# A change to a kernel

A Trainium2 kernel in Tile. Each change is traced through the code before it is run; then its result is given, and at the end why.

## The inputs

From the reference program:

~~~python
kernel_name = 'mk_gnn_preln_d2_gnn_r8_570a43'
~~~

The reference program's inputs, by name, type and shape:

~~~text
x: float32 [6250, 160]
src: int32 [100000]
dst: int32 [100000]
edge_attr_16: float32 [100000, 16]
edge_attr_4: float32 [100000, 4]
node_vec1: float32 [6250, 1]
L0_gnn_wm000: float32 [64, 1, 64]
L0_gnn_wm011: float32 [64, 1, 32]
L0_gnn_wm101: float32 [32, 1, 32]
L0_gnn_wm110: float32 [32, 1, 64]
L0_gnn_lm0: float32 [64, 64]
L0_gnn_lm1: float32 [32, 32]
L0_gnn_wu000: float32 [64, 64, 64]
L0_gnn_wu011: float32 [64, 32, 32]
L0_gnn_wu101: float32 [32, 64, 32]
L0_gnn_wu110: float32 [32, 32, 64]
L0_gnn_lu0: float32 [64, 64]
L0_gnn_lu1: float32 [32, 32]
L1_gnn_W_ss: float32 [64, 64]
L1_gnn_W_sv: float32 [64, 32]
L1_gnn_W_vs: float32 [32, 32]
L1_gnn_W_vv: float32 [32, 64]
L1_gnn_W_rad: float32 [160, 16]
L1_gnn_b_rad: float32 [160]
L1_gnn_L_s: float32 [64, 64]
L1_gnn_L_v: float32 [32, 32]
~~~

## The kernel

This version passes the check below. Parts that the changes do not touch are left out, as marked.

~~~python
import itertools
import math
from contextlib import ExitStack, nullcontext
import numpy as np
import concourse.bass as bass
import concourse.tile as tile
from concourse import mybir
from concourse.ap import dram_disjoint_views
from concourse.masks import make_identity
from concourse._compat import with_exitstack
F32 = mybir.dt.float32
I32 = mybir.dt.int32
# ... lines 13 to 15 left out
OP = mybir.AluOpType
PSUM = bass.MemoryType.PSUM
DRAM = bass.MemoryType.DRAM
P = 128
M0, M1 = 64, 32
V = 3 * M1
F = M0 + V
NT = 3
GB = 6
NTAB = 4
AHEAD = 3
WT = 12
BW = 25
# ... lines 29 to 35 stand in the diff
def pad_row(n):
    return n + P
@with_exitstack
def gnn_kernel(ctx: ExitStack, tc: tile.TileContext, a: dict, out: bass.AP):
    nc = tc.nc
    x = a["x"]
    N = x.shape[0]
    ET = a["src"].shape[1]
    E = ET * P
    T1W = F + M1 + 3 * M0
    oC1, oS1, oB1 = 0, M1, M1 + F
    ROWS = -(-(N + P + 1) // P) * P
# ... lines 48 to 55 stand in the diff
    agg = [dram.tile([ROWS, F], F32, name=f"wagg{j}") for j in range(2)]
    ident = const.tile([P, P], F32, name="ident")
    make_identity(nc, ident)
    zero = const.tile([P, 644], F32, name="zero")
    nc.gpsimd.memset(zero, 0.0)
    def weight(pool, name, scales=()):
        src = a[name]
        t = pool.tile(list(src.shape), F32, name="w_" + name)
        nc.scalar.dma_start(t, src)
        for lo, hi, s in scales:
            nc.vector.tensor_scalar_mul(t[:, lo:hi], t[:, lo:hi], s)
# ... lines 67 to 76 stand in the diff
        return t
    def iota(name, pattern, base, step, dtype=F32, pool=const):
        t = pool.tile([P] + [c for _, c in pattern], dtype, name=name)
        nc.gpsimd.iota(t, pattern=pattern, base=base, channel_multiplier=step,
                       allow_small_or_imprecise_dtypes=True)
# ... lines 82 to 88 stand in the diff
    nc.scalar.dma_start(pair_i, a["pairs"].to_broadcast([P, NP]))
    rel = const.tile([P, ET], F32, name="rel")
# ... lines 91 to 102 stand in the diff
        nc.vector.tensor_scalar_mul(r, src_f, 1.0 / BW)
        nc.vector.tensor_copy(q_i, r)
        nc.vector.tensor_copy(qb, q_i)
        nc.vector.scalar_tensor_tensor(r, qb, -float(BW), src_f, op0=OP.mult, op1=OP.add)
        nc.vector.tensor_single_scalar(r2, r, 0.0, op=OP.is_lt)
        nc.vector.tensor_sub(qb, qb, r2)
        nc.vector.tensor_single_scalar(r2, r, float(BW), op=OP.is_ge)
        nc.vector.tensor_add(qb, qb, r2)
        nc.vector.tensor_copy(q_i, qb)
        EP = -(-ET // 8) * 8
# ... lines 113 to 116 left out
        for j, (op, v) in enumerate(((OP.arith_shift_right, 4), (OP.bitwise_and, 15))):
            nc.vector.tensor_single_scalar(dig, q_i, v, op=op)
            nc.vector.tensor_copy(digb[:, :ET], dig)
            o = cp.tile([P, EP // 8, 16, 8], BF16, name="dig0") if j == 0 else \
                cp.tile([P, 16, EP // 8, 8], BF16, name="dig1")
# ... lines 122 to 131 left out
        nc.vector.tensor_reduce(same_t, ident.rearrange("p (h t) -> p t h", t=8), mybir.AxisListType.X, OP.add)
        same_h = cp.tile([P, 16], F32, name="same_h")
        nc.vector.tensor_reduce(same_h, idv, mybir.AxisListType.X, OP.add)
        cm = cp.tile([P, 16, 8], F32, name="cm")
# ... lines 136 to 142 stand in the diff
        cd = dram.tile([1, NBIN], F32, name="cd")
        nc.sync.dma_start(cd.rearrange("o (h l) -> (o h) l", h=16), cs)
        counts = cp.tile([P, NBIN], F32, name="counts")
        nc.sync.dma_start(counts, cd.to_broadcast([P, NBIN]))
# ... lines 147 to 149 left out
        nc.vector.tensor_tensor_scan(incl, counts, zb, 0.0, op0=OP.add, op1=OP.add)
        nc.vector.tensor_sub(start_f, incl, counts)
        nc.vector.tensor_copy(start_i, start_f[0:1])
        base_f = cp.tile([P, NW], F32, name="base_f")
# ... lines 154 to 166 stand in the diff
                                base_f[:, :ET // WT, None].to_broadcast([P, ET // WT, WT]), op=OP.subtract)
        if full < ET:
            nc.vector.tensor_scalar_sub(rel[:, full:], dst_f[:, full:], base_f[:, NW - 1:NW])
        nc.vector.tensor_tensor(r.rearrange("p (w t) -> p w t", t=WP), dst_f.rearrange("p (w t) -> p w t", t=WP),
# ... lines 171 to 177 stand in the diff
        nc.vector.tensor_sub(near[:, :NW - 2], base_f[:, 2:], base_f[:, :NW - 2])
        nc.vector.tensor_single_scalar(near[:, :NW - 2], near[:, :NW - 2], float(P), op=OP.is_lt)
        nc.vector.tensor_single_scalar(zb[:, :NB], counts[:, :NB], float(CAP), op=OP.is_gt)
        tot = cp.tile([P, 3], F32, name="tot")
        nc.vector.tensor_reduce(tot[:, 0:1], bad, mybir.AxisListType.X, OP.add)
        nc.vector.tensor_reduce(tot[:, 1:2], near[:, :NW - 2], mybir.AxisListType.X, OP.add)
# ... lines 184 to 224 stand in the diff
        w = flat.shape[1]
# ... lines 226 to 280 stand in the diff
            big = s.enter_context(tc.tile_pool(name="sb", bufs=2))
            pool = s.enter_context(tc.tile_pool(name="se", bufs=3))
            deep = s.enter_context(tc.tile_pool(name="sd", bufs=8))
            pc = s.enter_context(tc.tile_pool(name="spc", bufs=4, space=PSUM))
            pm = s.enter_context(tc.tile_pool(name="spm", bufs=2, space=PSUM))
# ... lines 286 to 305 left out
            G = 2 * WP
            CB = 4 * G
            blk = None
            for t0 in range(0, ET, G):
# ... lines 310 to 335 stand in the diff
                        j = t - t0
                        hot = deep.tile([P, NBIN], F16, name="hot")
                        nc.vector.tensor_scalar(hot, binb, qb[:, t:t + 1], None, op0=OP.is_equal)
                        rank = pc.tile([P, NBIN], F32, name="rank")
# ... lines 340 to 355 left out
    def update():
        with ExitStack() as s:
# ... lines 358 to 363 left out
            py = s.enter_context(tc.tile_pool(name="py", bufs=4, space=PSUM))
            pu = s.enter_context(tc.tile_pool(name="pu", bufs=1, space=PSUM))
            pt = s.enter_context(tc.tile_pool(name="pt", bufs=2, space=PSUM))
# ... lines 367 to 373 left out
            w1 = scaled("f1", f1)
            lu0 = scaled("flu0", c8)
            lu1 = scaled("lu1", c32)
            n0 = weight(wp, "fn0", [(0, 32, i3 * c8 * i2), (32, 96, c8 * i2)])
            n1 = weight(wp, "n1", [(0, 288, i3 * c32 * i2)])
            s1 = wp.tile([P, 28 + M1], F32, name="s1")
# ... lines 380 to 385 stand in the diff
            nc.gpsimd.iota(node, pattern=[[BW, 4], [1, 32]], base=0, channel_multiplier=0,
                           allow_small_or_imprecise_dtypes=True)
            nc.gpsimd.memset(node[:, :, BW:], -1.0)
            quad = wp.tile([P, 4, BW], F32, name="quad")
            nc.vector.tensor_copy(quad, ident.rearrange("p (b n) -> p b n", b=4)[:, :, 0:BW])
            def sums(r0, n, into):
                blocks = []
                for q in range(0, n // BW, 4):
# ... lines 394 to 396 left out
                    for b in range(nq):
                        with tc.issue_after(last[-1]) if last else nullcontext():
                            at = nc.sync.value_load(start_i[0:1, b0 + b:b0 + b + 1], min_val=0, max_val=E)
# ... lines 400 to 406 left out
                    p = pt.tile([P, 4 * P], F32, name="ptr")
# ... lines 408 to 411 left out
                    ag = pool.tile([P, 4, P], F32, name="ag", bufs=6)
# ... lines 413 to 421 left out
                for j in range(4):
                    p = pt.tile([P, 4 * P], F32, name="ptr")
                    for ag, c, nq in blocks:
                        nc.tensor.matmul(p[:, c:c + nq * BW], ag[:32 * nq, j],
                                         quad[:32 * nq, :nq].rearrange("p b n -> p (b n)"), start=True, stop=True)
                    t = two.tile([P, 4 * P], F32, name=f"a{j}")
                    nc.scalar.copy(t[:, :n], p[:, :n])
# ... lines 429 to 454 stand in the diff
                out1 = pu.tile([V, 4 * P], F32, name="out1")
                outs = (out0, out1)
                nc.tensor.matmul(out0[:M0, :n], lu0, x0[:, :n], start=True, stop=False)
                nc.tensor.matmul(out1[:, :n], lu1, x1[:, :n], start=True, stop=False)
                rounds = []
# ... lines 460 to 472 left out
                queue, xb = [], {}
                def second():
                    for pr, o, part, w in queue.pop(0):
                        k = o, part.start
                        left[k] -= 1
                        nc.tensor.matmul(outs[o][part, :n], w, pr[:, :n], start=k in fresh, stop=left[k] == 0)
                        fresh.discard(k)
                def times(one, other):
# ... lines 481 to 507 stand in the diff
                for _ in side:
                    pass
                u0 = pool.tile([P, 4 * P], F32, name="u0")
                u1 = pool.tile([V, 4 * P], F32, name="u1")
# ... lines 512 to 559 stand in the diff
    def windows():
        with ExitStack() as s:
# ... lines 562 to 564 left out
            once = s.enter_context(tc.tile_pool(name="wonce", bufs=1))
            pg = s.enter_context(tc.tile_pool(name="wpg", bufs=2, space=PSUM))
# ... lines 567 to 572 stand in the diff
                t0, nt = tiles[u]
                got[u] = gat.tile([P, NT, T1W], F32, name="wgot")
# ... lines 575 to 581 stand in the diff
            for u, (t0, nt) in enumerate(tiles):
                if u + AHEAD < len(tiles):
                    gather(u + AHEAD)
                w, first = t0 // WT, t0 % WT
# ... lines 586 to 591 left out
                q, half = t0 // GB, t0 % GB // NT
# ... lines 593 to 622 left out
                if t0 + nt - 1 == last:
                    o = pool.tile([P, F], F32, name="wo")
                    nc.scalar.copy(o, acc)
                    with tc.issue_after(wrote[-1]) if wrote else nullcontext():
                        row = nc.sync.value_load(base_i[0:1, w:w + 1], min_val=0, max_val=N - 1)
                    wrote.append(nc.sync.dma_start(agg[w % 2][bass.ds(row, P), :], o).ins)
    def last():
        with tc.tile_pool(name="fw", bufs=1) as wp, tc.tile_pool(name="f", bufs=3) as pool, \
# ... lines 631 to 653 stand in the diff
            keep = gs.enter_context(tc.tile_pool(name="gkeep", bufs=1))
            parts(const, keep)
    def parts(const, keep):
        T0W = 2 * F + M1 + 3 * M0
        T1W = F + M1 + 3 * M0
        oC0, oB0 = 2 * F, 2 * F + M1
        oC1, oB1 = F, F + M1
        NB = -(-N // P)
        NG = -(-NB // 4)
# ... lines 663 to 668 stand in the diff
        def weight(name, scales=()):
            src = a[name]
            t = const.tile(list(src.shape), F32, name="w_" + name)
            nc.scalar.dma_start(t, src)
            for lo, hi, s in scales:
                nc.vector.tensor_scalar_mul(t[:, lo:hi], t[:, lo:hi], s)
# ... lines 675 to 680 stand in the diff
            row = pwp.tile([P, P], F32, name="pwrow")
            for j in range(P):
# ... lines 683 to 687 left out
        groups = []
# ... lines 689 to 697 left out
        for tab, w in ((T0, T0W), (T1, T1W)):
# ... lines 699 to 701 left out
        with tc.tile_pool(name="a", bufs=2) as pool, tc.tile_pool(name="ap1", bufs=2, space=PSUM) as pt, \
                tc.tile_pool(name="ap2", bufs=2, space=PSUM) as pm:
            for g, r0, n, nb, rows in groups:
                xt = pool.tile([P, 4, F], F32, name="xt", bufs=3)
# ... lines 706 to 711 left out
                tt = pool.tile([P, 4, T0W], F32, name="tt")
                for b in range(nb):
                    c = slice(b * rows, (b + 1) * rows)
                    pp = pm.tile([P, 1024], F32, name="pp")
# ... lines 716 to 731 left out
                once = s.enter_context(tc.tile_pool(name="once", bufs=1))
# ... lines 733 to 763 left out
                        blocks[k] = ep.tile([GB * 16 + 1, CH, P], F32, name="blk")
# ... lines 765 to 809 left out
                    q = po.tile([P, NT, F + 1], F32, name="psum")
# ... lines 811 to 835 left out
            wp = s.enter_context(tc.tile_pool(name="wp", bufs=1))
# ... lines 837 to 839 left out
            py = s.enter_context(tc.tile_pool(name="py", bufs=4, space=PSUM))
            pu = s.enter_context(tc.tile_pool(name="pu", bufs=1, space=PSUM))
            pt = s.enter_context(tc.tile_pool(name="pt", bufs=2, space=PSUM))
# ... lines 843 to 857 left out
            pick = wp.tile([V, V, M1], F32, name="pick")
# ... lines 859 to 864 left out
            s0 = wp.tile([P, 62 + P], F32, name="s0")
# ... lines 866 to 887 left out
                    p = pt.tile([P, 4 * P], F32, name="ptr")
# ... lines 889 to 918 left out
                def second():
                    for pr, o, w in queue.pop(0):
                        left[o] -= 1
                        nc.tensor.matmul(outs[o][:, :cols], w, pr[:, :cols], start=False, stop=left[o] == 0)
# ... lines 923 to 937 left out
                u0 = pool.tile([M0, 4 * P], F32, name="u0")
                u1 = pool.tile([V, 4 * P], F32, name="u1")
# ... lines 940 to 942 left out
            def back(u0, u1, g, r0, n, nb, rows):
                h = hh[g]
                for b in range(nb):
                    c = slice(b * rows, (b + 1) * rows)
                    p = pt.tile([P, 4 * P], F32, name="ptr")
                    nc.tensor.transpose(p[:rows, 0:M0], u0[:, c], ident[:M0, :M0])
                    nc.tensor.transpose(p[:rows, M0:F], u1[:, c], ident[:V, :V])
                    nc.vector.tensor_add(xh[g][:rows, b], xh[g][:rows, b], p[:rows, 0:F])
                norm_relu(pool, xh[g], h, nb, rows)
                sT = transposed(pool, pt, h, nb, rows, 0, M0, "sT", "s")
                vT = transposed(pool, pt, h, nb, rows, M0, F, "vT", "s")
                tt = pool.tile([P, 4, T1W], F32, name="tt")
                for b in range(nb):
                    c = slice(b * rows, (b + 1) * rows)
                    p = pt.tile([P, 4 * P], F32, name="ptr")
                    for lo, lhs, w in ((0, sT, n0[:, 0:64]), (64, vT, n1[:, 0:96]),
                                       (160, sT, n0[:, 64:96]), (192, vT, n1[:, 96:288])):
                        nc.tensor.matmul(p[:rows, lo:lo + w.shape[1]], lhs[:, c], w, start=True, stop=True)
                    nc.scalar.copy(tt[:rows, b], p[:rows, :T1W])
                nc.sync.dma_start(rows_of(T1, r0, n, rows), tt[:rows, :nb])
# ... lines 963 to 970 left out
        ls = weight("ls", [(0, 64, c8)])
        lv = weight("lv", [(0, 96, c32)])
        edges(1)
        with tc.tile_pool(name="f", bufs=3) as pool, tc.tile_pool(name="fp1", bufs=2, space=PSUM) as pt, \
                tc.tile_pool(name="fp2", bufs=2, space=PSUM) as pm:
            for g, r0, n, nb, rows in groups:
# ... lines 977 to 980 left out
                sT = transposed(pool, pt, h, nb, rows, 0, M0, "sT", "s")
                vT = transposed(pool, pt, h, nb, rows, M0, F, "vT", "s")
                for b in range(nb):
                    c = slice(b * rows, (b + 1) * rows)
                    p = pm.tile([P, F], F32, name="pl")
                    nc.tensor.matmul(p[:rows, 0:M0], sT[:, c], ls, start=True, stop=True)
# ... lines 987 to 993 stand in the diff
        update()
        windows()
# ... lines 996 to 1074 left out
    back = np.empty_like(perm)
    back[perm] = np.arange(F)
    return np.ascontiguousarray(r.results[0]["out"][:, back])
~~~

## The check

Each version is built for the chip and then run in the instruction-level simulator with its race detector on. The run must end, and the outputs must be finite and agree with the reference within bounds. A version can fail by a data race, a semaphore race, a deadlock, NaN or inf, wrong values, a read of memory that it has not written, or a refusal by the build. The simulator fills memory that was never written with NaN and refuses most reads of bytes that still belong to an earlier tile. Tile gives a tile its slot at its first write; tiles of one tag take their slots in the order in which the code first writes them, while other ready work may be reordered; a deadlock over slots is found when the kernel is built. The race detector takes semaphore waits and drains, with what follows from them, as order. Queue order serves between TensorE's matmuls and transposes, except in the row-tile case below; on another engine it does not order a compute instruction's write after an earlier compute instruction's read, whatever the distance. It also counts as data races, when nothing orders them, two engines on one PSUM bank and 32-partition quadrant, reads included; two matmuls from different row tiles of one tiling mode into one bank and quadrant; and two Pool instructions in which different Q7 cores both read or both write the same 16 partitions, the cores being counted from each operand's start partition. A wait on an engine's compute instruction covers its earlier compute instructions. Most reads of SBUF or PSUM bytes last written under another tensor's name are refused, padding included.

## Change 1, to the kernel above

~~~diff
--- before.py
+++ after.py
@@ -29,7 +29,9 @@
 WP = 2
 NBIN = 256
 CAP = 512
-R = 125
+DW = 24
+GN = 500
+GP = 512
 NV = 16
 CW = 4
 EPS = 1e-5
@@ -48,8 +50,10 @@
     const = ctx.enter_context(tc.tile_pool(name="const", bufs=1))
     dram = ctx.enter_context(tc.tile_pool(name="dram", bufs=1, space=DRAM))
     T1 = dram.tile([ROWS, T1W], F32, name="T1")
-    T0 = dram.tile([N + BW, 5 * F], F32, name="T0s")
-    hT = dram.tile([F, N], F32, name="hT")
+    T0 = dram.tile([N + DW, 5 * F], F32, name="T0s")
+    NG = -(-N // GN)
+    hT = dram.tile([NG, F, GP], F32, name="hT")
+    hX = dram.tile([NG, 3, M0, GP], BF16, name="hX")
     xs = dram.tile([N, F], F32, name="xs")
     hs = dram.tile([N, F], F32, name="hs")
     msgs = dram.tile([E + CAP, F + 1], F32, name="msgs")
@@ -67,10 +71,10 @@
         return t
     i3, i2 = 1.0 / math.sqrt(3.0), 1.0 / math.sqrt(2.0)
     c96, c8, c32 = 1.0 / math.sqrt(96.0), 1.0 / 8.0, 1.0 / math.sqrt(32.0)
-    idx_i = {}
-    for n in ("dst", "src"):
-        idx_i[n] = const.tile([P, ET], I32, name=n + "_i")
-        nc.sync.dma_start(idx_i[n], a[n])
+    def index(pool, n):
+        t = pool.tile([P, ET], I32, name=n + "_i")
+        nc.sync.dma_start(t, a[n])
+        return t
     def edge_attr(pool):
         t = pool.tile([P, ET, 4], F32, name="attr")
         nc.sync.dma_start(t, a["attr4"])
@@ -82,7 +86,7 @@
         return t
     NW, NP = -(-ET // WT), -(-ET // WP)
     NB = N // BW
-    assert NB * BW == N and NB <= NBIN and ET % WP == 0
+    assert NB * BW == N and NB <= NBIN and ET % WP == 0 and GN % (4 * BW) == 0
     base_i = const.tile([P, NW], I32, name="base_i")
     nc.scalar.dma_start(base_i, a["heads"].to_broadcast([P, NW]))
     pair_i = const.tile([P, NP], I32, name="pair_i")
@@ -91,12 +95,13 @@
     lane = iota("lane", [[1, P]], 0, 0)
     fits_i = const.tile([1, 1], I32, name="fits_i")
     src_f = const.tile([P, ET], F32, name="src_f")
-    nc.vector.tensor_copy(src_f, idx_i["src"])
     qb = const.tile([P, ET], F32, name="qb")
     pairl = const.tile([P, NP], F32, name="pairl")
     start_f = const.tile([P, NBIN], F32, name="start_f")
     start_i = const.tile([1, NBIN], I32, name="start_i")
-    with tc.tile_pool(name="chk", bufs=1) as cp, tc.tile_pool(name="chkp", bufs=1, space=PSUM) as cpp:
+    def check(cp, cpp):
+        src_i, dst_i = index(cp, "src"), index(cp, "dst")
+        nc.vector.tensor_copy(src_f, src_i)
         q_i = cp.tile([P, ET], I32, name="q_i")
         r = cp.tile([P, ET], F32, name="r")
         r2 = cp.tile([P, ET], F32, name="r2")
@@ -136,7 +141,7 @@
         nc.vector.tensor_tensor(cm, cnt, same_t[:, None, :].to_broadcast([P, 16, 8]), op=OP.mult)
         cr = cp.tile([P, 16], F32, name="cr")
         nc.vector.tensor_reduce(cr, cm, mybir.AxisListType.X, OP.add)
-        cq = cpp.tile([16, 16], F32, name="cq")
+        cq = cpp.tile([16, 16], F32, name="cq", tag="small")
         nc.tensor.matmul(cq, same_h, cr, start=True, stop=True)
         cs = cp.tile([16, 16], F32, name="cs")
         nc.vector.tensor_copy(cs, cq)
@@ -154,13 +159,13 @@
         nc.vector.tensor_copy(base_f, base_i)
         pair_f = cp.tile([P, NP], F32, name="pair_f")
         nc.vector.tensor_copy(pair_f, pair_i)
-        five = iota("five", [[-5, BW - 1]], -5, 1, pool=cp)
+        five = iota("five", [[-5, DW - 1]], -5, 1, pool=cp)
         nc.vector.tensor_single_scalar(five, five, 0.0, op=OP.is_ge)
         node = cp.tile([P, 1], F32, name="node")
         nc.vector.tensor_reduce(node, five, mybir.AxisListType.X, OP.add)
         nc.vector.tensor_scalar_add(pairl, pair_f, node)
         dst_f = cp.tile([P, ET], F32, name="dst_f")
-        nc.vector.tensor_copy(dst_f, idx_i["dst"])
+        nc.vector.tensor_copy(dst_f, dst_i)
         full = ET // WT * WT
         nc.vector.tensor_tensor(rel[:, :full].rearrange("p (w t) -> p w t", t=WT),
                                 dst_f[:, :full].rearrange("p (w t) -> p w t", t=WT),
@@ -171,7 +176,7 @@
                                 pair_f[:, :, None].to_broadcast([P, NP, WP]), op=OP.subtract)
         bad = cp.tile([P, ET], F32, name="bad")
         nc.vector.tensor_single_scalar(bad, rel, 0.0, op=OP.is_lt)
-        for v, lim, op in ((rel, P - 1, OP.is_gt), (r, BW - 1, OP.is_gt), (r, 0, OP.is_lt)):
+        for v, lim, op in ((rel, P - 1, OP.is_gt), (r, DW - 1, OP.is_gt), (r, 0, OP.is_lt)):
             nc.vector.scalar_tensor_tensor(bad, v, float(lim), bad, op0=op, op1=OP.add)
         nc.vector.scalar_tensor_tensor(bad, dst_f, float(N), bad, op0=OP.is_lt, op1=OP.mult)
         near = cp.tile([P, NW], F32, name="near")
@@ -184,41 +189,41 @@
         nc.vector.tensor_reduce(tot[:, 2:3], zb[:, :NB], mybir.AxisListType.X, OP.add)
         one = cp.tile([P, 1], F32, name="one")
         nc.gpsimd.memset(one, 1.0)
-        fp = cpp.tile([1, 3], F32, name="fp")
+        fp = cpp.tile([1, 3], F32, name="fp", tag="small")
         nc.tensor.matmul(fp, one, tot, start=True, stop=True)
         fs = cp.tile([1, 1], F32, name="fs")
         nc.vector.tensor_reduce(fs, fp, mybir.AxisListType.X, OP.add)
         nc.vector.tensor_single_scalar(fits_i, fs, 0.0, op=OP.is_equal)
     def rows_of(t, r0, n, rows):
         return t[r0:r0 + n].rearrange("(b p) f -> p b f", p=rows)
-    def norm_relu(pool, xt, dst, nb, rows):
+    def norm_relu(pool, xt, dst, bl):
+        nb, most = len(bl), bl[0][1]
         mv = pool.tile([P, 4, 2], F32, name="mv")
         st = pool.tile([P, 4, 6], F32, name="st")
-        for b in range(nb):
+        if bl[-1][1] < most:
+            nc.gpsimd.memset(mv[:, nb - 1], 0.0)
+        for b, (_, rows) in enumerate(bl):
             nc.vector.bn_stats(st[:rows, b], xt[:rows, b])
             nc.vector.bn_aggr(mv[:rows, b], st[:rows, b])
         sd = pool.tile([P, 4], F32, name="sd")
-        nc.vector.tensor_scalar_add(sd[:rows, :nb], mv[:rows, :nb, 1], EPS)
-        nc.scalar.activation(sd[:rows, :nb], sd[:rows, :nb], AF.Sqrt)
+        nc.vector.tensor_scalar_add(sd[:most, :nb], mv[:most, :nb, 1], EPS)
+        nc.scalar.activation(sd[:most, :nb], sd[:most, :nb], AF.Sqrt)
         rs = pool.tile([P, 4], F32, name="rs")
-        nc.vector.reciprocal(rs[:rows, :nb], sd[:rows, :nb])
+        nc.vector.reciprocal(rs[:most, :nb], sd[:most, :nb])
         nm = pool.tile([P, 4], F32, name="nm")
-        nc.vector.scalar_tensor_tensor(nm[:rows, :nb], mv[:rows, :nb, 0], -1.0, rs[:rows, :nb],
+        nc.vector.scalar_tensor_tensor(nm[:most, :nb], mv[:most, :nb, 0], -1.0, rs[:most, :nb],
                                        op0=OP.mult, op1=OP.mult)
-        for b in range(nb):
+        for b, (_, rows) in enumerate(bl):
             nc.scalar.activation(dst[:rows, b], xt[:rows, b], AF.Relu,
                                  bias=nm[:rows, b:b + 1], scale=rs[:rows, b:b + 1])
-    def transposed(pool, psum, h, nb, rows, lo, hi, name, eng):
+    def transposed(pool, psum, h, bl, lo, hi, name):
         p = psum.tile([P, 4 * P], F32, name="ptr")
         w = hi - lo
-        for b in range(nb):
-            nc.tensor.transpose(p[:w, b * rows:(b + 1) * rows], h[:rows, b, lo:hi],
-                                ident[:rows, :rows])
+        for b, (c, rows) in enumerate(bl):
+            nc.tensor.transpose(p[:w, c:c + rows], h[:rows, b, lo:hi], ident[:rows, :rows])
         t = pool.tile([w, 4 * P], F32, name=name)
-        if eng == "v":
-            nc.vector.tensor_copy(t[:, :nb * rows], p[:w, :nb * rows])
-        else:
-            nc.scalar.copy(t[:, :nb * rows], p[:w, :nb * rows])
+        n = sum(bl[-1])
+        nc.scalar.copy(t[:, :n], p[:w, :n])
         return t
     def clear(tab):
         flat = tab.rearrange("(p r) f -> p (r f)", p=P)
@@ -226,55 +231,91 @@
         k = next(k for k in range(1, w) if w % k == 0 and w // k <= 640)
         nc.sync.dma_start(flat.rearrange("p (k c) -> p k c", k=k),
                           zero[:, None, :w // k].to_broadcast([P, k, w // k]))
-    groups = []
-    for r0 in range(0, N, 4 * R):
-        groups.append((r0, min(4 * R, N - r0), min(4 * R, N - r0) // R))
-    def tables():
+    def transfer(eng, tab, t, r0, n, store=False):
+        f = n // P
+        for lo, hi, rows in ((0, f, P), (f, f + 1, n - f * P)):
+            if hi > lo and rows:
+                d = rows_of(tab, r0 + lo * P, (hi - lo) * rows, rows)
+                if store:
+                    eng.dma_start(d, t[:rows, lo:hi])
+                else:
+                    eng.dma_start(t[:rows, lo:hi], d)
+    def blocks_of(n):
+        return [(c, min(P, n - c)) for c in range(0, n, P)]
+    groups = [(r0, min(GN, N - r0)) for r0 in range(0, N, GN)]
+    def tables(wp, pool, pt, pm):
         for lo in range(0, 5 * F, 400):
-            nc.scalar.dma_start(T0[N:N + BW, lo:lo + 400], zero[:BW, :400])
+            nc.scalar.dma_start(T0[N:N + DW, lo:lo + 400], zero[:DW, :400])
         for lo in range(N, ROWS, P):
             hi = min(lo + P, ROWS)
             nc.scalar.dma_start(T1[lo:hi, :], zero[:hi - lo, :T1W])
         nc.scalar.dma_start(msgs[E:E + CAP, :].rearrange("(p i) f -> p (i f)", p=P),
                             zero[:, :4 * (F + 1)])
-        with tc.tile_pool(name="aw", bufs=1) as wp, tc.tile_pool(name="a", bufs=2) as pool, \
-                tc.tile_pool(name="ap1", bufs=2, space=PSUM) as pt, \
-                tc.tile_pool(name="ap2", bufs=2, space=PSUM) as pm:
-            s0 = weight(wp, "fs0", [(0, 64, c8), (64, 160, c96)])
-            v0 = weight(wp, "fv0", [(0, 96, c32), (96, 192, c96), (192, 384, i3 * c96)])
-            stage = []
-            for i in range(2):
-                t = wp.tile([R, 22 * F + M0], F32, name=f"tt{i}")
-                nc.gpsimd.memset(t, 0.0)
-                stage.append(t)
-            for g, (r0, n, nb) in enumerate(groups):
-                xt = pool.tile([R, 4, F], F32, name="xt", bufs=3)
-                nc.sync.dma_start(xt[:, :nb], rows_of(x, r0, n, R))
-                h = pool.tile([R, 4, F], F32, name="h")
-                norm_relu(pool, xt, h, nb, R)
-                xo = pool.tile([R, 4, F], F32, name="xo")
-                nc.gpsimd.tensor_tensor(xo[:, :nb], xt[:, :nb], h[:, :nb], op=OP.add)
-                nc.sync.dma_start(rows_of(xs, r0, n, R), xo[:, :nb])
-                s = transposed(pool, pt, h, nb, R, 0, M0, "sT", "v")
-                v = transposed(pool, pt, h, nb, R, M0, F, "vT", "s")
-                nc.scalar.dma_start(hT[0:M0, r0:r0 + n], s[:, :n])
-                nc.scalar.dma_start(hT[M0:F, r0:r0 + n], v[:, :n])
-                tt = stage[g % 2]
-                tb = tt[:, :20 * F].rearrange("p (b j f) -> p b j f", b=4, j=5)
-                td = tt[:, 2 * F + M0:2 * F + M0 + 20 * F].rearrange("p (b c) -> p b c", b=4)
-                for b in range(nb):
-                    c = slice(b * R, (b + 1) * R)
-                    pp = pm.tile([P, 1024], F32, name="pp")
-                    nc.tensor.matmul(pp[:R, 0:160], s[:, c], s0, start=True, stop=True)
-                    nc.tensor.matmul(pp[:R, 512:896], v[:, c], v0, start=True, stop=True)
-                    nc.vector.tensor_copy(tb[:, b, 0:2, 0:M0], pp[:R, 0:128].rearrange("p (j f) -> p j f", j=2))
-                    nc.scalar.copy(tb[:, b, 0:2, M0:F], pp[:R, 512:704].rearrange("p (j f) -> p j f", j=2))
-                    nc.vector.tensor_copy(tb[:, b, 2:5, 0:M0], pp[:R, 704:896].rearrange("p (j f) -> p j f", j=3))
-                    nc.scalar.copy(td[:, b, 0:3 * 192].rearrange("p (k c) -> p k c", k=3)[:, :, 0:M1],
-                                   pp[:R, None, 128:160].to_broadcast([R, 3, M1]))
-                nc.sync.dma_start(rows_of(T0, r0, n, R), tt[:, :nb * 5 * F].rearrange("p (b c) -> p b c", b=nb))
-            for t in agg:
-                clear(t)
+        s0 = weight(wp, "fs0", [(0, 64, c8), (64, 160, c96)])
+        v0 = weight(wp, "fv0", [(0, 96, c32), (96, 192, c96), (192, 384, i3 * c96)])
+        stage = []
+        for i in range(3):
+            t = wp.tile([P, 22 * F + M0], F32, name=f"tt{i}")
+            nc.gpsimd.memset(t, 0.0)
+            stage.append(t)
+        starts = list(range(0, N, 4 * P))
+        xts = {}
+        def load(g):
+            xts[g] = pool.tile([P, 4, F], F32, name="xt", bufs=6)
+            transfer(nc.sync, x, xts[g], starts[g], min(4 * P, N - starts[g]))
+        for g in range(min(5, len(starts))):
+            load(g)
+        for g, r0 in enumerate(starts):
+            if g + 5 < len(starts):
+                load(g + 5)
+            n = min(4 * P, N - r0)
+            bl = blocks_of(n)
+            xt = xts.pop(g)
+            h = pool.tile([P, 4, F], F32, name="h")
+            norm_relu(pool, xt, h, bl)
+            xo = pool.tile([P, 4, F], F32, name="xo")
+            for b, (_, rows) in enumerate(bl):
+                nc.gpsimd.tensor_tensor(xo[:rows, b], xt[:rows, b], h[:rows, b], op=OP.add)
+            transfer(nc.gpsimd, xs, xo, r0, n, store=True)
+            ps = pt.tile([P, 4 * P], F32, name="ptr")
+            pv = pt.tile([P, 4 * P], F32, name="ptr")
+            for b, (c, rows) in enumerate(bl):
+                nc.tensor.transpose(ps[:M0, c:c + rows], h[:rows, b, 0:M0], ident[:rows, :rows])
+                nc.tensor.transpose(pv[:V, c:c + rows], h[:rows, b, M0:F], ident[:rows, :rows])
+            s = pool.tile([M0, 4 * P], F32, name="sT")
+            v = pool.tile([V, 4 * P], F32, name="vT")
+            nc.vector.tensor_copy(s[:, :n], ps[:M0, :n])
+            nc.scalar.copy(v[:, :n], pv[:V, :n])
+            parts = [pool.tile([M0, 4 * P], BF16, name=f"s{j}") for j in range(3)]
+            rest = pool.tile([M0, 4 * P], F32, name="rest")
+            nc.scalar.copy(parts[0][:, :n], ps[:M0, :n])
+            nc.gpsimd.tensor_tensor(rest[:, :n], s[:, :n], parts[0][:, :n], op=OP.subtract)
+            nc.gpsimd.tensor_copy(parts[1][:, :n], rest[:, :n])
+            nc.gpsimd.tensor_tensor(parts[2][:, :n], rest[:, :n], parts[1][:, :n], op=OP.subtract)
+            cut = min(GN - r0 % GN, n)
+            for lo, hi in ((0, cut), (cut, n)):
+                if hi > lo:
+                    q, c = divmod(r0 + lo, GN)
+                    nc.scalar.dma_start(hT[q, 0:M0, c:c + hi - lo], s[:, lo:hi])
+                    nc.scalar.dma_start(hT[q, M0:F, c:c + hi - lo], v[:, lo:hi])
+                    for j in range(3):
+                        nc.gpsimd.dma_start(hX[q, j, :, c:c + hi - lo], parts[j][:, lo:hi])
+            tt = stage[g % 3]
+            tb = tt[:, :20 * F].rearrange("p (b j f) -> p b j f", b=4, j=5)
+            td = tt[:, 2 * F + M0:2 * F + M0 + 20 * F].rearrange("p (b c) -> p b c", b=4)
+            for b, (c, rows) in enumerate(bl):
+                pp = pm.tile([P, 1024], F32, name="pp")
+                nc.tensor.matmul(pp[:rows, 0:160], s[:, c:c + rows], s0, start=True, stop=True)
+                nc.tensor.matmul(pp[:rows, 512:896], v[:, c:c + rows], v0, start=True, stop=True)
+                nc.vector.tensor_copy(tb[:rows, b, 0:2, 0:M0], pp[:rows, 0:128].rearrange("p (j f) -> p j f", j=2))
+                nc.scalar.copy(td[:rows, b, 0:3 * 192].rearrange("p (k c) -> p k c", k=3)[:, :, 0:M1],
+                               pp[:rows, None, 128:160].to_broadcast([rows, 3, M1]))
+                nc.vector.tensor_copy(tb[:rows, b, 2:5, 0:M0],
+                                      pp[:rows, 704:896].rearrange("p (j f) -> p j f", j=3))
+                nc.scalar.copy(tb[:rows, b, 0:2, M0:F], pp[:rows, 512:704].rearrange("p (j f) -> p j f", j=2))
+            transfer(nc.sync, T0, tt[:, :20 * F].rearrange("p (b c) -> p b c", b=4), r0, n, store=True)
+        for t in agg:
+            clear(t)
     def scatter():
         with ExitStack() as s:
             wp = s.enter_context(tc.tile_pool(name="sw", bufs=1))
@@ -310,26 +351,26 @@
                 nt = min(G, ET - t0)
                 if t0 % CB == 0:
                     nb = min(CB, ET - t0) * P
-                    dstb = big.tile([5 * BW, CB * P], I32, name="dstb")
-                    nc.sync.dma_start(dstb[:, :nb], a["dstrow"][0:1, t0 * P:t0 * P + nb].to_broadcast([5 * BW, nb]))
-                    attb = big.tile([5 * BW, CB * P], F32, name="attb")
+                    dstb = big.tile([5 * DW, CB * P], I32, name="dstb")
+                    nc.sync.dma_start(dstb[:, :nb], a["dstrow"][0:1, t0 * P:t0 * P + nb].to_broadcast([5 * DW, nb]))
+                    attb = big.tile([5 * DW, CB * P], F32, name="attb")
                     nc.sync.dma_start(attb[:, :nb], a["attr5"][None, :, t0 * P:t0 * P + nb]
-                                      .to_broadcast([BW, 5, nb]))
+                                      .to_broadcast([DW, 5, nb]))
                 pr = pm.tile([P, G, 256], F32, name="pmsg")
                 rec = pool.tile([P, G, F + 1], F32, name="rec")
                 pos = pool.tile([P, G], F32, name="pos")
                 for w in range(t0 // WP, (t0 + nt) // WP):
-                    tw = pool.tile([5 * BW, F], F32, name="tw", bufs=6)
+                    tw = pool.tile([5 * DW, F], F32, name="tw", bufs=6)
                     at = nc.sync.value_load(pair_i[0:1, w:w + 1], min_val=0, max_val=N - 1) \
                         if blk is None else None
                     if blk is not None:
                         with tc.issue_after(blk):
                             at = nc.sync.value_load(pair_i[0:1, w:w + 1], min_val=0, max_val=N - 1)
-                    blk = nc.sync.dma_start(tw, T0[bass.ds(at, BW), :].rearrange("n (j f) -> (n j) f", j=5)).ins
+                    blk = nc.sync.dma_start(tw, T0[bass.ds(at, DW), :].rearrange("n (j f) -> (n j) f", j=5)).ins
                     o = (w * WP % CB) * P
-                    d = pool.tile([5 * BW, WP, P], F32, name="d")
+                    d = pool.tile([5 * DW, WP, P], F32, name="d")
                     nc.vector.scalar_tensor_tensor(d.rearrange("p t e -> p (t e)"), dstb[:, o:o + WP * P],
-                                                   pairl[:5 * BW, w:w + 1], attb[:, o:o + WP * P],
+                                                   pairl[:5 * DW, w:w + 1], attb[:, o:o + WP * P],
                                                    op0=OP.is_equal, op1=OP.mult)
                     for i in range(WP):
                         t = w * WP + i
@@ -380,6 +421,10 @@
             nc.gpsimd.memset(s1, 0.0)
             for i in range(4):
                 nc.gpsimd.memset(s1[32 * i:32 * i + 32, 28 + i:29 + i], 1.0)
+            pick = wp.tile([V, M1, M0], BF16, name="pick")
+            for i in range(3):
+                c = slice(M1 * i, M1 * i + M1)
+                nc.vector.tensor_copy(pick[c], ident[c, c, None].to_broadcast([M1, M1, M0]))
             both = wp.tile([P, M0], F32, name="both")
             nc.vector.tensor_add(both, ident[:, 0:M0], ident[:, M0:P])
             node = wp.tile([P, 4, 32], F32, name="node")
@@ -429,26 +474,29 @@
                     outs.append(t)
                     yield
                 into.append(outs)
-            def loads(r0, n):
-                c = slice(r0, r0 + n)
+            def loads(g, n):
                 x0 = two.tile([M0, 4 * P], F32, name="x0")
-                nc.sync.dma_start(x0[:, :n], hT[0:M0, c])
+                nc.sync.dma_start(x0[:, :n], hT[g, 0:M0, :n])
                 x1 = two.tile([V, 4 * P], F32, name="x1")
-                nc.sync.dma_start(x1[:, :n], hT[M0:F, c])
+                nc.sync.dma_start(x1[:, :n], hT[g, M0:F, :n])
                 x1k = two.tile([P, 3, 4 * P], F32, name="x1k")
                 for i in range(4):
                     nc.sync.dma_start(x1k[M1 * i:M1 * i + M1, :, :n],
-                                      hT[M0:F, c].rearrange("(k v) n -> v k n", k=3))
-                return x0, x1, x1k
-            def rows(r0, n, lo, each, reps):
+                                      hT[g, M0:F, :n].rearrange("(k v) n -> v k n", k=3))
+                x3 = two.tile([V, 2, 4 * P], BF16, name="x3")
+                for i in range(3):
+                    nc.sync.dma_start(x3[M1 * i:M1 * i + M1, :, :n],
+                                      hX[g, i, :, :n].rearrange("(s u) n -> u s n", s=2))
+                return x0, x1, x1k, x3
+            def rows(g, n, lo):
                 t = wide.tile([P, CW, 4 * P], F32, name="xb")
-                for i in range(each):
-                    src = hT[lo:lo + CW * each, r0:r0 + n].rearrange("(c i) n -> i c n", i=each)
+                for i in range(4):
+                    src = hT[g, lo:lo + CW * 4, :n].rearrange("(c i) n -> i c n", i=4)
                     (nc.sync if i % 2 else nc.scalar).dma_start(
-                        t[reps * i:reps * i + reps, :, :n], src[i:i + 1].to_broadcast([reps, CW, n]))
+                        t[M1 * i:M1 * i + M1, :, :n], src[i:i + 1].to_broadcast([M1, CW, n]))
                 return t
-            def products(r0, n, sides, ag, side):
-                x0, x1, x1k = sides
+            def products(g, n, sides, ag, side):
+                x0, x1, x1k, x3 = sides
                 a0, a1k = ag[0], ag[1:]
                 halves = (slice(0, M0), slice(M0, P))
                 out0 = pu.tile([P, 4 * P], F32, name="out0")
@@ -481,27 +529,30 @@
                     pr = prod.tile([P, 4 * P], F32, name="pr")
                     nc.vector.tensor_tensor(pr[:, :n], one, other, op=OP.mult)
                     return pr
-                for r in rounds:
+                def first(w, rhs):
+                    y = py.tile([P, 4 * P], F32, name="y")
+                    nc.tensor.matmul(y[:, :n], w, rhs, start=True, stop=True)
+                    return y[:, :n]
+                for j, r in enumerate(rounds):
                     made = []
+                    c = r[0][1]
                     if r[0][0] == "y":
-                        c = r[0][1]
-                        ys = []
-                        for half, rhs in zip(halves, (x0, a0)):
-                            y = py.tile([P, 4 * P], F32, name="y")
-                            nc.tensor.matmul(y[:, :n], w1[half, c], rhs[half, :n], start=True, stop=True)
-                            ys.append(y)
+                        ys = [first(w1[half, c], rhs[half, :n]) for half, rhs in zip(halves, (x0, a0))]
                         for y, others in zip(ys, (a1k, [x1k[:, k] for k in range(3)])):
-                            for _, _, k, o, part, w in r:
-                                made.append((times(y[:, :n], others[k][:, :n]), o, part, w))
+                            made += [(times(y, others[k][:, :n]), o, part, w) for _, _, k, o, part, w in r]
+                    elif r[0][0] == "x":
+                        ys = [first(pick[:, (2 * e[1]) % M1:][:, :2].rearrange("p i v -> p (i v)"),
+                                    x3[:, 2 * e[1] // M1, :n]) for e in r]
+                        made = [(times(y, e[2][:, :n]),) + e[3:] for y, e in zip(ys, r)]
                     else:
-                        for kind, c, other, o, part, w in r:
-                            if c % CW == 0:
-                                xb[kind] = rows(r0, n, 2 * c, 2, M0) if kind == "x" else \
-                                    rows(r0, n, M0 + 4 * c, 4, M1)
-                            made.append((times(xb[kind][:, c % CW, :n], other[:, :n]), o, part, w))
+                        if c % CW == 0:
+                            xb = rows(g, n, M0 + 4 * c)
+                        made = [(times(xb[:, e[1] % CW, :n], e[2][:, :n]),) + e[3:] for e in r]
                     queue.append(made)
-                    if len(queue) > 1:
+                    if len(queue) > 3 or r[0][0] == "y" and len(queue) > 1:
                         second()
+                        if len(queue) > 1 and r[0][0] != "y":
+                            second()
                     next(side, None)
                 while queue:
                     second()
@@ -512,48 +563,47 @@
                 nc.scalar.copy(u0[:, :n], out0[:, :n])
                 nc.scalar.copy(u1[:, :n], out1[:, :n])
                 return u0, u1
-            def back(u0, u1, r0, n, nb):
-                xo = pool.tile([R, 4, F], F32, name="uxo")
-                nc.sync.dma_start(xo[:, :nb], rows_of(xs, r0, n, R))
-                for b in range(nb):
-                    c = slice(b * R, (b + 1) * R)
+            def back(u0, u1, r0, n):
+                bl = blocks_of(n)
+                xo = pool.tile([P, 4, F], F32, name="uxo")
+                transfer(nc.sync, xs, xo, r0, n)
+                for b, (c, rows) in enumerate(bl):
                     p = pt.tile([P, 4 * P], F32, name="ptr")
-                    nc.tensor.matmul(p[:R, 0:M0], u0[:, c], both, start=True, stop=True)
-                    nc.tensor.transpose(p[:R, M0:F], u1[:, c], ident[:V, :V])
-                    nc.vector.tensor_add(xo[:, b], xo[:, b], p[:R, 0:F])
+                    nc.tensor.matmul(p[:rows, 0:M0], u0[:, c:c + rows], both, start=True, stop=True)
+                    nc.tensor.transpose(p[:rows, M0:F], u1[:, c:c + rows], ident[:V, :V])
+                    nc.vector.tensor_add(xo[:rows, b], xo[:rows, b], p[:rows, 0:F])
                     yield
-                nc.sync.dma_start(rows_of(xs, r0, n, R), xo[:, :nb])
-                h = pool.tile([R, 4, F], F32, name="uh")
-                norm_relu(pool, xo, h, nb, R)
-                nc.sync.dma_start(rows_of(hs, r0, n, R), h[:, :nb])
+                transfer(nc.sync, xs, xo, r0, n, store=True)
+                h = pool.tile([P, 4, F], F32, name="uh")
+                norm_relu(pool, xo, h, bl)
+                transfer(nc.sync, hs, h, r0, n, store=True)
                 yield
-                sT = transposed(pool, pt, h, nb, R, 0, M0, "sT", "s")
+                sT = transposed(pool, pt, h, bl, 0, M0, "sT")
                 yield
-                vT = transposed(pool, pt, h, nb, R, M0, F, "vT", "s")
+                vT = transposed(pool, pt, h, bl, M0, F, "vT")
                 yield
-                tt = pool.tile([R, 4, T1W], F32, name="utt")
-                for b in range(nb):
-                    c = slice(b * R, (b + 1) * R)
+                tt = pool.tile([P, 4, T1W], F32, name="utt")
+                for b, (c, rows) in enumerate(bl):
                     p = pt.tile([P, 4 * P], F32, name="ptr")
-                    nc.tensor.matmul(p[:R, 0:96], sT[:, c], n0, start=True, stop=True)
-                    nc.tensor.matmul(p[:R, 96:384], vT[:, c], n1, start=True, stop=True)
-                    nc.scalar.copy(tt[:, b], p[:R, :T1W])
+                    nc.tensor.matmul(p[:rows, 0:96], sT[:, c:c + rows], n0, start=True, stop=True)
+                    nc.tensor.matmul(p[:rows, 96:384], vT[:, c:c + rows], n1, start=True, stop=True)
+                    nc.scalar.copy(tt[:rows, b], p[:rows, :T1W])
                     yield
-                nc.sync.dma_start(rows_of(T1, r0, n, R), tt[:, :nb])
+                transfer(nc.sync, T1, tt, r0, n, store=True)
             last = []
             into = []
-            for _ in sums(groups[0][0], groups[0][1], into):
+            for _ in sums(*groups[0], into):
                 pass
-            sides = loads(*groups[0][:2])
+            sides = loads(0, groups[0][1])
             rest = iter(())
-            for g, (r0, n, nb) in enumerate(groups):
+            for g, (r0, n) in enumerate(groups):
                 more = []
                 if g + 1 < len(groups):
-                    nxt = loads(*groups[g + 1][:2])
-                    more.append(sums(groups[g + 1][0], groups[g + 1][1], into))
-                u = products(r0, n, sides, into[g], itertools.chain(rest, *more))
+                    nxt = loads(g + 1, groups[g + 1][1])
+                    more.append(sums(*groups[g + 1], into))
+                u = products(g, n, sides, into[g], itertools.chain(rest, *more))
                 sides = nxt
-                rest = back(*u, r0, n, nb)
+                rest = back(*u, r0, n)
             for _ in rest:
                 pass
     tiles = [(t, min(NT, ET - t)) for t in range(0, ET, NT)]
@@ -567,6 +617,7 @@
             pa = s.enter_context(tc.tile_pool(name="wpa", bufs=2, space=PSUM))
             rad = weight(once, "rad")
             attr = edge_attr(once)
+            src_i = index(once, "src")
             CH = 22
             got, blocks = {}, {}
             def gather(u):
@@ -575,7 +626,7 @@
                 for i in range(nt):
                     nc.gpsimd.indirect_dma_start(
                         out=got[u][:, i], out_offset=None, in_=T1[:, :],
-                        in_offset=bass.IndirectOffsetOnAxis(ap=idx_i["src"][:, t0 + i:t0 + i + 1], axis=0))
+                        in_offset=bass.IndirectOffsetOnAxis(ap=src_i[:, t0 + i:t0 + i + 1], axis=0))
             for u in range(min(AHEAD, len(tiles))):
                 gather(u)
             acc, wrote = None, []
@@ -631,23 +682,25 @@
                 tc.tile_pool(name="fp1", bufs=2, space=PSUM) as pt, tc.tile_pool(name="fp2", bufs=2, space=PSUM) as pm:
             ls = weight(wp, "ls", [(0, 64, c8)])
             lv = weight(wp, "lv", [(0, 96, c32)])
-            for r0, n, nb in groups:
+            for r0 in range(0, N, 4 * P):
+                n = min(4 * P, N - r0)
+                bl = blocks_of(n)
                 ts = []
                 for j, src in enumerate((agg[0], agg[1], hs, xs)):
-                    t = pool.tile([R, 4, F], F32, name=f"fl{j}")
-                    (nc.sync if j % 2 else nc.scalar).dma_start(t[:, :nb], rows_of(src, r0, n, R))
-                    ts.append(t[:, :nb])
-                nc.vector.tensor_add(ts[0], ts[0], ts[1])
-                nc.vector.tensor_add(ts[0], ts[0], ts[2])
-                sT = transposed(pool, pt, ts[0], nb, R, 0, M0, "sT", "s")
-                vT = transposed(pool, pt, ts[0], nb, R, M0, F, "vT", "s")
-                for b in range(nb):
-                    c = slice(b * R, (b + 1) * R)
+                    t = pool.tile([P, 4, F], F32, name=f"fl{j}")
+                    transfer(nc.sync if j % 2 else nc.scalar, src, t, r0, n)
+                    ts.append(t)
+                for b, (c, rows) in enumerate(bl):
+                    nc.vector.tensor_add(ts[0][:rows, b], ts[0][:rows, b], ts[1][:rows, b])
+                    nc.vector.tensor_add(ts[0][:rows, b], ts[0][:rows, b], ts[2][:rows, b])
+                sT = transposed(pool, pt, ts[0], bl, 0, M0, "sT")
+                vT = transposed(pool, pt, ts[0], bl, M0, F, "vT")
+                for b, (c, rows) in enumerate(bl):
                     p = pm.tile([P, F], F32, name="pl")
-                    nc.tensor.matmul(p[:R, 0:M0], sT[:, c], ls, start=True, stop=True)
-                    nc.tensor.matmul(p[:R, M0:F], vT[:, c], lv, start=True, stop=True)
-                    nc.vector.tensor_add(ts[3][:, b], ts[3][:, b], p[:R])
-                nc.sync.dma_start(rows_of(out, r0, n, R), ts[3])
+                    nc.tensor.matmul(p[:rows, 0:M0], sT[:, c:c + rows], ls, start=True, stop=True)
+                    nc.tensor.matmul(p[:rows, M0:F], vT[:, c:c + rows], lv, start=True, stop=True)
+                    nc.vector.tensor_add(ts[3][:rows, b], ts[3][:rows, b], p[:rows])
+                transfer(nc.sync, out, ts[3], r0, n, store=True)
     def general():
         with ExitStack() as gs:
             const = gs.enter_context(tc.tile_pool(name="gconst", bufs=1))
@@ -663,6 +716,7 @@
         T0 = dram.tile([ROWS, T0W], F32, name="gT0")
         T1 = dram.tile([ROWS, T1W], F32, name="gT1")
         agg = [[dram.tile([ROWS, F], F32, name=f"agg{l}_{j}") for j in range(NTAB)] for l in range(2)]
+        idx_i = {k: index(const, k) for k in ("src", "dst")}
         rowno = const.tile([P, 1], F32, name="rowno")
         nc.gpsimd.iota(rowno, pattern=[[0, 1]], base=N, channel_multiplier=1,
                        allow_small_or_imprecise_dtypes=True)
@@ -675,6 +729,37 @@
             return t
         m0 = weight("m0", [(0, 64, c96), (64, 128, c8), (128, 160, c96)])
         m1 = weight("m1", [(0, 96, c96), (96, 192, c32), (192, 384, i3 * c96)])
+        def rows_of(t, r0, n, rows):
+            return t[r0:r0 + n].rearrange("(b p) f -> p b f", p=rows)
+        def norm_relu(pool, xt, dst, nb, rows):
+            mv = pool.tile([P, 4, 2], F32, name="mv")
+            st = pool.tile([P, 4, 6], F32, name="st")
+            for b in range(nb):
+                nc.vector.bn_stats(st[:rows, b], xt[:rows, b])
+                nc.vector.bn_aggr(mv[:rows, b], st[:rows, b])
+            sd = pool.tile([P, 4], F32, name="sd")
+            nc.vector.tensor_scalar_add(sd[:rows, :nb], mv[:rows, :nb, 1], EPS)
+            nc.scalar.activation(sd[:rows, :nb], sd[:rows, :nb], AF.Sqrt)
+            rs = pool.tile([P, 4], F32, name="rs")
+            nc.vector.reciprocal(rs[:rows, :nb], sd[:rows, :nb])
+            nm = pool.tile([P, 4], F32, name="nm")
+            nc.vector.scalar_tensor_tensor(nm[:rows, :nb], mv[:rows, :nb, 0], -1.0, rs[:rows, :nb],
+                                           op0=OP.mult, op1=OP.mult)
+            for b in range(nb):
+                nc.scalar.activation(dst[:rows, b], xt[:rows, b], AF.Relu,
+                                     bias=nm[:rows, b:b + 1], scale=rs[:rows, b:b + 1])
+        def transposed(pool, psum, h, nb, rows, lo, hi, name, eng):
+            p = psum.tile([P, 4 * P], F32, name="ptr")
+            w = hi - lo
+            for b in range(nb):
+                nc.tensor.transpose(p[:w, b * rows:(b + 1) * rows], h[:rows, b, lo:hi],
+                                    ident[:rows, :rows])
+            t = pool.tile([w, 4 * P], F32, name=name)
+            if eng == "v":
+                nc.vector.tensor_copy(t[:, :nb * rows], p[:w, :nb * rows])
+            else:
+                nc.scalar.copy(t[:, :nb * rows], p[:w, :nb * rows])
+            return t
         pw = const.tile([P, 1], F32, name="pw")
         pw25 = const.tile([P, 1], F32, name="pw25")
         with tc.tile_pool(name="pwp", bufs=1) as pwp:
@@ -987,7 +1072,11 @@
                     nc.tensor.matmul(p[:rows, M0:F], vT[:, c], lv, start=True, stop=True)
                     nc.vector.tensor_add(xh[g][:rows, b], xh[g][:rows, b], p[:rows])
                 nc.sync.dma_start(rows_of(out, r0, n, rows), xh[g][:rows])
-    tables()
+    with tc.tile_pool(name="aw", bufs=1) as wp, tc.tile_pool(name="a", bufs=2) as pool, \
+            tc.tile_pool(name="ap1", bufs=2, space=PSUM) as pt, tc.tile_pool(name="ap2", bufs=2, space=PSUM) as pm:
+        with tc.tile_pool(name="chk", bufs=1) as cp, tc.tile_pool(name="chkp", bufs=1, space=PSUM) as cpp:
+            check(cp, cpp)
+            tables(wp, pool, pt, pm)
     fits = nc.values_load(fits_i[0:1, 0:1], min_val=0, max_val=1)
     with tc.If(fits == 1) as branch:
         scatter()
~~~

### Trace

1. The diff in order.
   - Constants: `R` goes; `DW = 24`, `GN = 500`, `GP = 512` come.
   - DRAM: `T0` gets `N + DW` rows, `hT` becomes `[NG, F, GP]`, `hX` `[NG, 3, M0, GP]` BF16 is new.
   - `index()` replaces the const `idx_i`. The check becomes `check(cp, cpp)`; `cq` and `fp` share tag `small`; the limit becomes `DW - 1`.
   - `norm_relu` and `transposed` take block lists; `transfer` and `blocks_of` are new.
   - `tables` walks 512 rows with three stage tiles, `xt` bufs=6, bf16 `parts` and `rest`.
   - `scatter` uses 120 partitions. `update` adds `pick` and `x3`, makes the x rows by matmul, and deepens the queue.
   - `windows` loads its own `src_i`; `last` uses 128-row blocks; `parts` gets the old helpers; both pool sets open around check and tables.

2. PSUM with the pools joined. `ap1` holds 2 banks and `ap2` two tiles of 4096 bytes, 4 banks. Two banks remain for `chkp`: `small` takes one, and a count tile in the left-out lines can take the other. `cq` is read by `tensor_copy(cs, cq)` before `fp` is first written, and nothing reads it later, so the one slot turns over. The printed tiles fit in 8.

3. SBUF there. Each stage tile is 3584 × 4 = 14336 bytes, three make 43008. `xt` is 6 × 2560 = 15360, `h` and `xo` 10240, `sT`, `vT` and `rest` 12288, `parts` 6144. That is about 87 KB before const and the check's tiles, against 208 KiB. The total depends on ET, which is not printed.

4. Transfers. n=512: f=4, one DMA `t[:128, 0:4]`, the tail has 0 rows and is skipped. n=500: f=3 covers 384 rows, then 116 rows from r0+384 go into `t[:116, 3:4]`. n below 128: f=0, only the tail runs. `blocks_of(500)` gives (0,128), (128,128), (256,128), (384,116), the same layout. `sum(bl[-1])` is 384+116=500. Every later read of `xt`, `xo`, `h` and `tt` is cut to `rows` per block.

5. Does `norm_relu` read unwritten statistics? `sd[:most, :nb]` reads 128 rows of the last block while `bn_aggr` writes 116. The line `nc.gpsimd.memset(mv[:, nb - 1], 0.0)` writes them first, giving sqrt(EPS), finite. With a single block `most` equals its rows. Tile orders the memset against `bn_aggr`, since they overlap in `mv`.

6. Regrouping 512 into 500. r0=0: cut=500, pieces (0,500) to q=0 c=0 and (500,512) to q=1 c=0. r0=512: remainder 12, cut=488; q=1 c=12..500, then 24 columns at q=2 c=0. A piece over 500 needs 12g above 488, so g=41; the assert `NB <= NBIN` holds N to 6400, g at most 12. So all columns `:n` of `hT` and `hX` are written and the padding up to 512 is never read.

7. Prefetch: five loads first, then at trip g load g+5 while g is live, six tiles for `bufs=6`. The tile of g-1 has been consumed by code already written. No slot cycle.

8. bf16 parts. `parts[0]` is a ScalarE copy of `ps` and `s` a VectorE copy of the same bank; the two reads must not coincide. Tile serialises two engines in one tensor's bank. Pool then works only on SBUF tiles starting at partition 0, so each core keeps its partitions. Three bf16 parts carry about 24 bits. The DMAs to `hX` are bf16 to bf16.

9. Stage columns. `td` starts at 384 with step 800: columns 384, 576, 768, each 32 wide, inside planes j=2,3,4 at offsets 64, 96, 128. The last slice ends at 384+3200=3584, the tile's width. The other cells stay zero from the memset, and no later write dirties them.

10. Windows of 24 rows. `five` has 23 terms, so partition 119 gets node 23. `tw`, `d`, `dstb` and `attb` all have 120 partitions. A start at N-1 ends at N+23, within `N + DW`; rows N.. are zeroed from `zero[:DW, :400]`. An edge past 23 raises `bad`, and the general branch is taken instead. Lines 340 to 355 are left out, so their slices cannot be checked.

11. The new x product. `x3[32i+u, s]` holds part i of scalar 32s+u. `pick[32i+u, v, m]` is 1 where u=v, with source and destination both starting at 32i. For entry c, the slice from (2c)%32 of width 2 gives 128 columns; output partition 64i+m is the sum of three parts of scalar 2c+i, from half 2c//32. The old `rows` put `hT[2c+i]` on partitions 64i.., the same value. Last c=31: slice from 30, half 1, in bounds. Both operands are bf16 with K=96, into FP32, 500 columns in one bank. `times` then has one PSUM input.

12. Which entries share a round? Lines 460 to 472 are left out. The branch now goes by `r[0][0]` and loads `xb` at most once per round; a mixed round would be wrong. Nothing printed shows one.

13. Could the deeper queue deadlock? Up to four rounds of `pr` wait in code order, and the buffer count of `prod` is left out. An old `pr` is released by its own `second()` matmul, which needs that `pr` and earlier accumulations into `outs`; none of these needs a newer `pr` or a newer `y`. A `y` is released by `times`, which needs a `pr` slot, again freed by ready matmuls. With other ready work reorderable there is no cycle. The order of `start` and `stop` stays the queue's order.

14. Update space: `pick` is 4096 bytes, `x3` 2048 per buffer, against two index tiles of 4·ET gone from const. PSUM stays 4+2+2 banks. The growth is small and the total is not formable.

15. Names. `parts` defines the old `rows_of`, `norm_relu` and `transposed` before its printed uses, and `idx_i` in gconst. `windows` writes `src_i` by DMA before `gather`. Names made inside `check` are now local; the tiles seen shared (`src_f`, `qb`, `rel`, `pairl`, `start_i`, `fits_i`) are declared outside.

16. Weighing: no printed line leads to a failure. The riskiest new access is the 128-row read of `mv` with 116 rows written, closed by the `memset`; next the `hX` regrouping, closed by `cut`. What remains are hidden rounds, hidden buffer counts and space. The forecast is that the version passes.

Verdict before the run: it passes the check (chance of passing: 77 in 100).

### Result

The version passed the check. It also gave the right result on a Trainium2 chip.

## Why change 1 passed

A near version produced NaN or inf:

~~~text
NonfiniteError: hT_62 has 768 nan elements, 2.4%
~~~

From that version to this one:

~~~diff
--- before.py
+++ after.py
@@ -293,5 +293,5 @@
             nc.gpsimd.tensor_copy(parts[1][:, :n], rest[:, :n])
             nc.gpsimd.tensor_tensor(parts[2][:, :n], rest[:, :n], parts[1][:, :n], op=OP.subtract)
-            cut = min(-r0 % GN, n)
+            cut = min(GN - r0 % GN, n)
             for lo, hi in ((0, cut), (cut, n)):
                 if hi > lo:
~~~

The fragile place is the regrouping of 512-column batches into 500-column groups. `q, c = divmod(r0 + lo, GN)` places a whole piece in one group, so every piece must stop at a group boundary. `cut = min(GN - r0 % GN, n)` ensures that. At r0=0 it is 500: columns 0 to 499 go to group 0, and 500 to 511 go to group 1, columns 0 to 11.

The near version has `min(-r0 % GN, n)`. It gives the same value except where `r0 % GN` is 0. At r0=0 it gives 0, so the first piece is skipped and (0,512) goes whole to group 0. The 12 extra columns fit silently in the padding that `GP = 512` provides, and columns 0 to 11 of group 1 are never written. `loads` then reads `hT[g, 0:M0, :n]` for g=1: 64 × 12 = 768 unwritten elements out of 64 × 500 = 32000, which is 2.4%. Both figures match the message; that this load is the one reported is likely, since the message names only the tensor.

The deciding rule comes from the checker as stated: memory never written holds NaN. The written ranges come from the code.

The trace in hindsight. The deciding step is 6, which runs r0=0 and r0=512 by hand, gets cuts 500 and 488, and bounds g at 12, against the 41 needed for a piece over 500. Step 16 ranks this regrouping second, behind the `mv` read; the near version shows that it is where one expression decides the result. Step 2 (other count tiles), step 10 (lines 340 to 355), step 12 (make-up of the rounds), step 13 (`prod` buffers) and the totals of steps 3 and 14 rest on left-out lines. The pass settles for the build and the check that space sufficed and no slot cycle arose, and that the rounds gave right values. The chip run gave the right result too.

To carry over. When batches of one size are stored into groups of another, compute the split point where a batch starts exactly on a group boundary, the first trip included, and check that padding cannot hide an overlong piece while the next group's first columns stay unwritten.
